# A change to a kernel

A Trainium2 kernel in raw Bass. Each change is traced through the code before it is run; then its result is given, and at the end why.

## The inputs

From the reference program:

~~~python
kernel_name = 'mk_decoder_postln_d1_seqx_r8_d9b96c'
~~~

The reference program's inputs, by name, type and shape:

~~~text
x: float32 [1, 1024, 128]
ctx_1024: float32 [1, 6404, 128]
L0_attn_U: float32 [128, 32]
L0_xattn_Wq: float32 [128, 128]
L0_xattn_bq: float32 [128]
L0_xattn_Wk: float32 [128, 128]
L0_xattn_bk: float32 [128]
L0_xattn_Wv: float32 [128, 128]
L0_xattn_bv: float32 [128]
L0_xattn_Wo: float32 [128, 128]
L0_xattn_bo: float32 [128]
L0_ffn_clip_x: float32 [1]
L0_ffn_clip_down: float32 [1]
L0_ffn_w_gate: float32 [352, 128]
L0_ffn_w_up: float32 [352, 128]
L0_ffn_w_down: float32 [128, 352]
~~~

## The kernel

This version passes the check below. Parts that the changes do not touch are left out, as marked.

~~~python
import math
from contextlib import ExitStack
import concourse.bass as bass
from concourse import mybir
F32 = mybir.dt.float32
BF16 = mybir.dt.bfloat16
I32 = mybir.dt.int32
ALU = mybir.AluOpType
ACT = mybir.ActivationFunctionType
AX = mybir.AxisListType
P = 128
D = 128
R = 32
T = 1024
TQ = T // P
HQ = 512
S = 6404
# ... lines 18 to 24 left out
G = 4
NG = H // G
# ... lines 27 to 33 left out
BU = 3
# ... lines 35 to 37 left out
NP = 8
# ... lines 39 to 46 left out
I = 352
IT = -(-I // P)
ISPANS = [(P, 0, 2), (I - 2 * P, 2, 3)]
EPS = 1e-5
QMAX = 127.0
ROUND = 1.5 * 2.0 ** 23
# ... lines 53 to 58 left out
EW = 512
EH = EW // 2
# ... lines 61 to 70 left out
def decoder_layer(nc, x, ctx_in, U, Wq, bq, Wk, bk, Wv, bv, Wo, bo, clip_x, clip_down,
                  w_gate, w_up, w_down, out, score_limit=SCORE_LIMIT):
    stack = ExitStack()
    with stack:
        def sb(name, shape, dt=F32):
            return stack.enter_context(nc.sbuf_tensor(name, shape, dt))
        def sem(name):
            return stack.enter_context(nc.semaphore(name))
# ... lines 79 to 81 left out
        ps = stack.enter_context(nc.psum_tensor("ps", [P, 8, 512], F32))
        ACC = [6, 7]
        ident = sb("ident", [P, P])
# ... lines 85 to 88 left out
        round_col = sb("round_col", [P, 1])
        unround_col = sb("unround_col", [P, 1])
# ... lines 91 to 96 left out
        wo_sb = sb("wo_sb", [D, D])
# ... lines 98 to 100 left out
        bv_sq = sb("bv_sq", [P, D])
        bo_bc = sb("bo_bc", [P, D])
        clips = sb("clips", [P, 2])
        sig = sb("sig", [P, 2])
        x_nat = sb("x_nat", [P, TQ, D])
        x_t = sb("x_t", [P, T])
        y_rhs = sb("y_rhs", [P, HQ])
        y_lhs = sb("y_lhs", [P, T])
# ... lines 109 to 111 left out
        o_t = sb("o_t", [P, T])
# ... lines 113 to 116 left out
        res = sb("res", [P, TQ, D])
        x1 = sb("x1", [P, TQ, D])
        x1_bo = sb("x1_bo", [P, TQ, D])
        x2 = sb("x2", [P, TQ, D])
        ctx_nat = sb("ctx_nat", [P, 4, CT, D])
        ctx_t = sb("ctx_t", [P, 3, CK])
        bias_rows = sb("bias_rows", [2, D])
        bias_turned = sb("bias_turned", [2, D])
# ... lines 125 to 130 left out
        bound = sb("bound", [1, D])
# ... lines 132 to 138 left out
        e_f = sb("e_f", [P, EW])
        e_u = sb("e_u", [P, EW])
        e_pow = sb("e_pow", [P, EW], I32)
        acc_sb = sb("acc_sb", [P, HQ])
# ... lines 143 to 149 stand in the diff
        shift_f = sb("shift_f", [16, 2, P])
        shift_parts = sb("shift_parts", [16, 3, P], BF16)
        w_gu = sb("w_gu", [P, 2, IT, D])
        w_dn = sb("w_dn", [P, I])
        w_gu_max = sb("w_gu_max", [P, 2, IT])
        w_gu_scale = sb("w_gu_scale", [P, 2, IT])
        w_gu_inv = sb("w_gu_inv", [P, 2, IT])
        w_dn_s = sb("w_dn_s", [P, 3])
        w_gu_q = sb("w_gu_q", [P, 2, IT, D], BF16)
        w_dn_q = sb("w_dn_q", [P, I], BF16)
        w_gu_t = sb("w_gu_t", [P, 2, I], BF16)
        w_dn_t = sb("w_dn_t", [P, IT, D], BF16)
# ... lines 162 to 164 left out
        act_s = sb("act_s", [P, 8])
        dn_s = sb("dn_s", [P, 1])
        gu_s = sb("gu_s", [P, 2, IT])
        xq_t = sb("xq_t", [P, T], BF16)
        probs_flat = probs.rearrange("p n u t -> p (n u t)")
        attn_e = probs_flat[:, (NP * BU * 512 - TQ * T):].rearrange("p (j t) -> p j t", j=TQ)
        kr = probs[:, 0].rearrange("p u t -> p (u t)").rearrange("p (k t) -> p k t", k=4)
        hq = k_parts.rearrange("p a b c -> p (a b c)")[:, 0:IT * T].rearrange("p (i t) -> p i t", i=IT)
        silu = attn_e[:, 0:IT, :]
# ... lines 174 to 180 stand in the diff
        w_turned, wo_loaded, x1_bo_ready = sem("w_turned"), sem("wo_loaded"), sem("x1_bo_ready")
        consts_ready = sem("consts_ready")
        dve_step, act_step, pool_step = sem("dve_step"), sem("act_step"), sem("pool_step")
        zeros_ready, ident_ready, y_consts_ready = sem("zeros_ready"), sem("ident_ready"), sem("y_consts_ready")
# ... lines 185 to 218 left out
        g_turned, g_shift_step = sem("g_turned"), sem("g_shift_step")
        w_t_made, w_t_copied = sem("w_t_made"), sem("w_t_copied")
        wo_pad_zeroed, wo_pad_loaded, den_sel_ready = (
# ... lines 222 to 236 stand in the diff
            sem("out_var"), sem("out_std"), sem("out_shift"), sem("out_act"), sem("out_dve"))
        out_written = sem("out_written")
        class Chain:
            def __init__(self, engine, semaphore):
                self.engine, self.semaphore, self.count = engine, semaphore, 0
            def step(self, instruction):
                self.count += 1
                instruction.then_inc(self.semaphore, 1)
                self.engine.wait_ge(self.semaphore, self.count)
# ... lines 246 to 249 left out
        def row_bc(ap):
            v = ap.rearrange("(a n) -> a n", a=1)
            return bass.AP(v.tensor, v.offset, [[0, P], [1, ap.shape[0]]])
# ... lines 253 to 272 left out
        def load_k(sp, slot, chunk, group, signal, counter=None, count=None):
            src = k_parts_dram[chunk, 0, group, :]
            rows = P // (NG * R2)
            starts = [[sp.snap(src.offset + n * (P * CK) + r * (rows * CK)) for r in range(R2)]
# ... lines 277 to 287 left out
        def load_q(sp, slot, half, group_rows, group, signal, counter=None, count=None, only=None,
                   shifts=True):
# ... lines 290 to 324 left out
        def general_shift_dve(dve):
            with dve.Fori(0, 2 * NG) as n:
# ... lines 327 to 342 left out
                dve.tensor_tensor(shift_f[:, 1, :], shift_f[:, 0, :], shift_parts[:, 0, :],
                                  ALU.subtract).then_inc(g_shift_step, 1)
# ... lines 345 to 347 left out
                dve.tensor_tensor(shift_parts[:, 2, :], shift_f[:, 1, :], shift_parts[:, 1, :],
                                  ALU.subtract).then_inc(g_shift_step, 1)
# ... lines 350 to 368 left out
        def _(sp):
# ... lines 370 to 402 left out
            sp.dma_start(wo_sb[:], Wo).then_inc(wo_loaded, 16)
# ... lines 404 to 447 left out
            for ph in range(PHASES):
# ... lines 449 to 454 left out
                for c in range(KS, NC):
                    load((ph + c) % KS, f0 + (c - KS + 1) * BPC, c, g)
                    if c - KS < 2 * len(Q_PARTS) and ph < PHASES - 1:
                        load_q(sp, 1 - ph % 2, (ph + 1) // NG, slice(32 * after, 32 * after + 32), after,
# ... lines 459 to 463 left out
                if ph:
                    half, g = divmod(ph - 1, NG)
                    sp.wait_ge(att_ready, ph)
                    for k in range(G):
                        sp.dma_start(o_t[32 * g + DH * k:32 * g + DH * k + DH, HQ * half:HQ * half + HQ],
                                     att_rows[32 * k:32 * k + DH, :]).then_inc(o_written, 16)
            sp.wait_ge(out_dve, 1)
            sp.dma_start(out_rows[:, HALF:TQ, :], res[:, HALF:TQ, :]).then_inc(out_written, 16)
            sp.wait_ge(out_written, 32)
        @block.gpsimd
        def _(pool):
            chain = Chain(pool, pool_step)
            chain.step(pool.memset(ident[:], 0.0))
            pool.affine_select(out=ident[:], in_=ident[:], compare_op=ALU.not_equal, fill=1.0, base=0,
                               pattern=[[-1, P]], channel_multiplier=1).then_inc(ident_ready, 1)
            pool.memset(eps_col[:], EPS)
            pool.memset(round_col[:], ROUND)
            pool.memset(unround_col[:], -ROUND)
            chain.step(pool.memset(last_rows[:], 1.0))
            pool.wait_ge(w_loaded, W_LOADS)
            for w, turned in ((wk_sb, wk_turned), (bias_rows, bias_turned)):
                for r in range(R2):
                    to = turned[:].rearrange("p (g r d i) -> p g r d i", g=NG, r=R2, i=G2)[:, :, r]
                    of = w[:].rearrange("p (g i r d) -> p g r d i", g=NG, r=R2, i=G2)[:, :, r]
                    pool.tensor_copy(to, of).then_inc(w_turned, 1)
            chain.step(pool.tensor_scalar(wq_sb[:], wq_sb[:], QSCALE, None, ALU.mult))
# ... lines 490 to 494 left out
            chain.step(pool.affine_select(out=last_rows[:], in_=last_rows[:], compare_op=ALU.is_ge,
                                          fill=0.0, base=LAST - P // G, pattern=[[-(P // G), G]],
                                          channel_multiplier=1))
            chain.step(pool.affine_select(out=last_rows[:], in_=last_rows[:], compare_op=ALU.is_ge,
                                          fill=0.0, base=P // G - 1, pattern=[[P // G, G]],
                                          channel_multiplier=-1))
            pool.memset(ones_sq[:], 1.0).then_inc(probs_ready, 2)
# ... lines 502 to 508 stand in the diff
                pool.wait_ge(k_mid_ready, n + 1)
                pool.tensor_tensor(k_parts[:, n % KP, 2, :], kr[:, n % 4, :], k_parts[:, n % KP, 1, :],
                                   ALU.subtract).then_inc(k_parts_ready, 1)
# ... lines 512 to 514 left out
            pool.tensor_copy(ident_bf[:], ident[:])
# ... lines 516 to 521 left out
            pool.tensor_tensor(q_parts[:, 1, 2, :], qr[:, 1, :], q_parts[:, 1, 1, :], ALU.subtract
# ... lines 523 to 528 left out
            pool.tensor_tensor(
                x1_bo[:], x1[:],
                bass.AP(bo_bc[:].tensor, bo_bc[:].offset, [list(bo_bc[:].ap[0]), [0, TQ], [1, D]]),
                ALU.add).then_inc(x1_bo_ready, 1)
            wait_values_copied(pool, NC - 1)
            wait_values_copied(pool, NC - 2)
            pool.tensor_tensor(v_all[:, NT - 1].rearrange("p (g k) d -> p g k d", k=G),
                               v_all[:, NT - 1].rearrange("p (g k) d -> p g k d", k=G),
                               bass.AP(last_rows[:].tensor, last_rows[:].offset,
                                       [list(last_rows[:].ap[0]), [0, NG], [1, G], [0, DH + 1]]),
                               ALU.mult).then_inc(v_ready, 1)
            def stage(slot, m, tile, head):
                pool.wait_ge(v_ready, 1)
                pool.wait_ge(values_done, m * VPC + VPC)
                pool.tensor_copy(
                    v_op[:, slot].rearrange("p j (h d) -> p j h d", h=G),
                    v_all[:, bass.ds(tile, CT), head:head + G, :]).then_inc(v_staged, 1)
            def powers(ph, c):
                pool.wait_ge(e_step, E_STEPS * (e_count(ph, c) - 1) + 2)
                pool.tensor_scalar(e_pow[:], e_low(e_t[:]), float(2 ** 23), float(EXP2_LEAD),
                                   ALU.mult, ALU.add).then_inc(e_pow_ready, 1)
            for ph in range(PHASES):
                for c in range(NC):
                    m = ph * NC + c
# ... lines 553 to 579 stand in the diff
            act.dma_start(u_sb[:], bass.AP(U.tensor, U.offset, [[R, D], [0, 4], [1, R]])
                          ).then_inc(u_loaded, 16)
            act.dma_start(wk_sb[:], Wk).then_inc(w_loaded, 16)
            act.dma_start(bias_rows[0:1, :], bk.rearrange("(a n) -> a n", a=1)).then_inc(w_loaded, 16)
# ... lines 584 to 588 left out
            act.activation(x_t[:, HQ:T], ps[:, 1, :], ACT.Copy).then_inc(x_t_act, 1)
# ... lines 590 to 599 left out
            def first_part(n):
# ... lines 601 to 606 left out
                act.activation(k_parts[:, n % KP, 0, :], ps[:, k_bank(n), 0:CK], ACT.Identity,
                               bias=bias_cols[:, 0:1]).then_inc(k_hi_ready, 1)
# ... lines 609 to 615 left out
            for j in range(TQ):
                act.wait_ge(dist_done, j + 1)
                act.activation(attn_e[:, j, :], ps[:, 0:2, :], ACT.Exp,
                               bias=neg_n[:, j:j + 1], scale=2.0,
# ... lines 620 to 626 left out
            act.activation(o_t[:, 0:HQ], ps[:, 2, :], ACT.Copy).then_inc(o_t_act, 1)
# ... lines 628 to 638 left out
            act.activation(rstd[:], mean_var[:, :, 1], ACT.Sqrt, bias=eps_col[:]).then_inc(std_ready, 1)
            act.wait_ge(shift_ready, 1)
            for j in range(X1_DVE, TQ):
                last = act.activation(x1[:, j, :], res[:, j, :], ACT.Identity,
                                      scale=rstd[:, j:j + 1], bias=shift[:, j:j + 1])
# ... lines 644 to 650 left out
            def first_query_part(half):
                act.wait_ge(q_made, half + 1)
                act.activation(q_parts[:, half, 0, :], ps[:, 2 + half, :], ACT.Identity,
                               bias=bias_cols[:, 1:2]).then_inc(q_hi_ready, 1)
# ... lines 655 to 670 left out
            act.activation(sig[:], clips[:], ACT.Exp, scale=-1.0).then_inc(sig_ready, 1)
            act.wait_ge(k_parts_ready, NC)
            def exponentials(b, count, columns=BU * 512):
                act.wait_ge(scores_done, count)
                bank = BU * (b % 2)
                act.activation(probs[:, b % NP].rearrange("p u t -> p (u t)")[:, 0:columns],
                               ps[:, bank:bank + BU, :].rearrange("p u t -> p (u t)")[:, 0:columns],
                               ACT.Exp, scale=1.0 / LOG2E).then_inc(probs_ready, 1)
# ... lines 679 to 692 left out
            def deviation(js, var, count, signal):
                act.wait_ge(var, count)
                act.activation(rstd[:, js], mean_var[:, js, 1], ACT.Sqrt, bias=eps_col[:]
                               ).then_inc(signal, 1)
            def row(target, j, source):
                return act.activation(target[:, j, :], source, ACT.Identity,
                                      scale=rstd[:, j:j + 1], bias=shift[:, j:j + 1])
            deviation(slice(0, 4), ln_var, 1, ln_std)
            act.wait_ge(values_done, V_AHEAD + VPC * NC * PHASES)
            act.wait_ge(acc_step, ACC_STEPS * (PHASES - 1))
            for half in range(2):
                cols = slice(EH * half, EH * half + EH)
                act.activation(acc_sb[:, cols], ps[:, ACC[0], cols], ACT.Copy).then_inc(acc_copied, 1)
            act.wait_ge(ln_shift, 1)
            for j in range(HALF):
                last = row(x2, j, res[:, j, :])
            last.then_inc(x2_act, 1)
            deviation(slice(4, 6), ln_var, 2, ln_std)
            deviation(slice(6, 8), ln_var, 3, ln_std)
            act.wait_ge(ln_shift, 2)
            for j in (4, 5):
                last = row(x2, j, ps[:, 3, P * (j - 4):P * (j - 4) + P])
            last.then_inc(x2_act, 1)
            act.preload_act_table(ACT.Silu)
            act.wait_ge(scale_ready, 1)
            act.wait_ge(x2_turned, 1)
            act.activation(x2_t[:, 0:EH], ps[:, 0, 0:EH], ACT.Identity, scale=act_s[:, 1:2],
                           bias=round_col[:]).then_inc(xr_ready, 1)
            act.wait_ge(x2_turned, 2)
            act.activation(x2_t[:, HQ:T], ps[:, 5, :], ACT.Identity, scale=act_s[:, 1:2],
                           bias=round_col[:]).then_inc(xr_ready, 1)
            act.wait_ge(gu_s_ready, 2)
            for u in SILU_ORDER:
                i, half, rows = FFN_UNITS[u]
                cols = slice(HQ * half, HQ * half + HQ)
                gate, up = FFN_BANKS[u]
                act.wait_ge(gu_done, 2 * u + 1)
                act.activation(silu[0:rows, i, cols], ps[0:rows, gate, :], ACT.Silu,
                               scale=gu_s[0:rows, 0, i:i + 1]).then_inc(silu_ready, 1)
                if u in POOL_UNITS:
                    act.wait_ge(gu_done, 2 * u + 2)
                    act.activation(h_f[0:rows, i, cols], ps[0:rows, up, :], ACT.Copy,
# ... lines 735 to 746 stand in the diff
                act.activation(o_s[:, a:b], ps[:, bank, 0:b - a], ACT.Identity, scale=dn_s[:]
                               ).then_inc(o_scaled_act, 1)
            deviation(slice(0, 4), out_var, 1, out_std)
            deviation(slice(4, 8), out_var, 2, out_std)
            act.wait_ge(out_shift, 1)
            for j in range(HALF):
                last = row(res, j, ps[:, 0, P * j:P * j + P])
            last.then_inc(out_act, 1)
            act.wait_ge(out_act, 1)
            act.dma_start(out_rows[:, 0:HALF, :], res[:, 0:HALF, :]).then_inc(out_written, 16)
        def spread(dve, tiles):
            for j, tile in tiles:
                last = dve.bn_stats(stats[:, j, :], tile)
            return last
        def moments(dve, js):
            for j in js:
                last = dve.bn_aggr(mean_var[:, j, :], stats[:, j, :])
            return last
        def normalise(dve, target, tiles):
            for j, tile in tiles:
                last = dve.tensor_scalar(target[:, j, :], tile, mean_var[:, j, 0:1],
                                         rstd[:, j:j + 1], ALU.subtract, ALU.mult)
            return last
        def res_rows(js):
            return [(j, res[:, j, :]) for j in js]
        def bank_rows(bank, js):
            return [(j, ps[:, bank, P * n:P * n + P]) for n, j in enumerate(js)]
        @block.vector
        def _(dve):
# ... lines 776 to 791 left out
            dve.tensor_scalar(bias_cols[:, 1:2], ps[:, 5, 1:2], QSCALE, None, ALU.mult
# ... lines 793 to 796 left out
            dve.tensor_copy(y_lhs[0:R, HQ:T], ps[0:R, 3, :])
            dve.tensor_copy(y_lhs[2 * R:3 * R, HQ:T], ps[2 * R:3 * R, 3, :]).then_inc(y_ready_dve, 1)
            def second_part(n):
# ... lines 800 to 802 left out
                dve.scalar_tensor_tensor(out=kr[:, n % 4, :], in0=ps[:, k_bank(n), 0:CK],
                                         scalar=bias_cols[:, 0:1], in1=k_parts[:, n % KP, 0, :],
                                         op0=ALU.add, op1=ALU.subtract).then_inc(k_r_ready, 1)
# ... lines 806 to 817 left out
            def ffn_weights(part):
# ... lines 819 to 845 left out
                elif part == 5:
# ... lines 847 to 850 left out
                    dve.memset(wo_pad[:], 0.0).then_inc(wo_pad_zeroed, 1)
# ... lines 852 to 861 left out
            dve.tensor_copy(o_t[:, HQ:T], ps[:, 3, :]).then_inc(o_t_dve, 1)
# ... lines 863 to 880 left out
            dve.scalar_tensor_tensor(out=shift[:], in0=mean_var[:, :, 0], scalar=-1.0, in1=rstd[:],
                                     op0=ALU.mult, op1=ALU.mult).then_inc(shift_ready, 1)
# ... lines 883 to 887 left out
            dve.tensor_copy(x_t[:, HQ:T], ps[:, 3, :]).then_inc(x1_t_dve, 1)
# ... lines 889 to 892 left out
            def second_query_part(half):
                dve.wait_ge(q_hi_ready, half + 1)
                dve.scalar_tensor_tensor(out=qr[:, half, :], in0=ps[:, 2 + half, :],
                                         scalar=bias_cols[:, 1:2], in1=q_parts[:, half, 0, :],
                                         op0=ALU.add, op1=ALU.subtract).then_inc(q_r_ready, 1)
# ... lines 898 to 925 left out
            dve.tensor_tensor(bo_bc[:], bo_bc[:], ps[:, 3, 0:D], ALU.add).then_inc(bo_ready, 1)
# ... lines 927 to 956 left out
            def take(ph, c):
                block = ph * BPP + c * BPC + E_BLOCK
                bank = BU * (block % 2) + BU - 1
# ... lines 960 to 971 left out
            def power(ph, c):
# ... lines 973 to 985 left out
                for n, cols in enumerate(halves):
                    dve.wait_ge(e_step, done + 6 + n + 1)
                    dve.wait_ge(e_pow_ready, e_count(ph, c))
                    dve.scalar_tensor_tensor(out=e_f[:, cols], in0=e_f[:, cols], scalar=e,
                                             in1=e_pow[:, cols].bitcast(F32), op0=ALU.add, op1=ALU.mult
                                             ).then_inc(e_step, 1)
                for n, cols in enumerate(halves):
                    dve.wait_ge(e_step, done + 8 + n + 1)
                    dve.scalar_tensor_tensor(
                        out=probs[:, block % NP, BU - 1, 512 - EW + cols.start:512 - EW + cols.stop],
                        in0=e_u[:, cols], scalar=b, in1=e_f[:, cols], op0=ALU.add, op1=ALU.mult
                        ).then_inc(e_probs, 1)
            def turn_acc():
                acc_chain.step(dve.transpose(acc_t[:].rearrange("p n d -> p (n d)"), acc_sb[:]))
                acc_chain.step(dve.reciprocal(att_rden[:], acc_t[:, :, DH]))
                acc_chain.step(dve.tensor_tensor(
                    acc_t[:, :, 0:DH], acc_t[:, :, 0:DH],
                    bass.AP(att_rden[:].tensor, att_rden[:].offset,
                            [list(att_rden[:].ap[0]), [1, HQ // R], [0, DH]]), ALU.mult))
# ... lines 1005 to 1018 left out
            dve.wait_ge(res_projected, 1)
            chain.step(dve.tensor_tensor(res[:, 0:HALF, :].rearrange("p j d -> p (j d)"), ps[:, 2, :],
                                         x1_bo[:, 0:HALF, :].rearrange("p j d -> p (j d)"), ALU.add))
            chain.step(spread(dve, res_rows(range(HALF))))
            moments(dve, range(HALF)).then_inc(ln_var, 1)
            def inverse(js, std, count):
                dve.wait_ge(std, count)
                chain.step(dve.reciprocal(rstd[:, js], rstd[:, js]))
            def shifted(js, signal):
                dve.scalar_tensor_tensor(out=shift[:, js], in0=mean_var[:, js, 0], scalar=-1.0,
                                         in1=rstd[:, js], op0=ALU.mult, op1=ALU.mult).then_inc(signal, 1)
            inverse(slice(0, 4), ln_std, 1)
            shifted(slice(0, 4), ln_shift)
            for half, cols in enumerate(halves):
# ... lines 1033 to 1043 stand in the diff
            moments(dve, (4, 5)).then_inc(ln_var, 1)
            def largest(column, tile, rows=P):
                return dve.tensor_reduce(gmax[0:rows, column:column + 1], tile, AX.X, ALU.max,
                                         apply_absolute_value=True)
            def on_diagonal(n, column, clip):
                dve.tensor_scalar(diag[:, n, :], ident[:], gmax[:, column:column + 1],
                                  sig[:, clip:clip + 1], ALU.mult, ALU.mult).then_inc(diag_ready, 1)
            dve.wait_ge(x2_act, 1)
            chain.step(largest(0, x2[:, 0:HALF, :].rearrange("p j d -> p (j d)")))
            on_diagonal(0, 0, 0)
            dve.wait_ge(res_projected, 3)
            chain.step(spread(dve, bank_rows(4, (6, 7))))
            moments(dve, (6, 7)).then_inc(ln_var, 1)
            inverse(slice(4, 6), ln_std, 2)
            shifted(slice(4, 6), ln_shift)
            inverse(slice(6, 8), ln_std, 3)
            normalise(dve, x2, bank_rows(4, (6, 7))).then_inc(x2_dve, 1)
            dve.wait_ge(x2_act, 2)
            dve.wait_ge(x2_dve, 1)
            chain.step(largest(1, x2[:, HALF:TQ, :].rearrange("p j d -> p (j d)")))
            on_diagonal(1, 1, 0)
            def scales(count, columns, at):
                dve.wait_ge(max_spread, count)
                chain.step(dve.tensor_reduce(act_s[:, at:at + 1], ps[:, 7, 0:columns], AX.X, ALU.max))
                dve.reciprocal(act_s[:, at + 1:at + 2], act_s[:, at:at + 1]).then_inc(scale_ready, 1)
            scales(2, 2 * P, 0)
            dve.wait_ge(scale_ready, 1)
# ... lines 1071 to 1076 stand in the diff
                chain.step(dve.tensor_scalar(xq_t[:, cols], x2_t[:, cols], ROUND, QMAX, ALU.subtract,
                                             ALU.min))
                dve.tensor_scalar(xq_t[:, cols], xq_t[:, cols], -QMAX - 1.0, None, ALU.max
                                  ).then_inc(xq_ready, 1)
            dve.wait_ge(gu_s_ready, 2)
            def largest_of(u):
                i, half, rows = FFN_UNITS[u]
                return largest(2 + u, h_f[0:rows, i, HQ * half:HQ * half + HQ], rows)
            for n, u in enumerate(DVE_UNITS):
                i, half, rows = FFN_UNITS[u]
                cols = slice(HQ * half, HQ * half + HQ)
# ... lines 1088 to 1092 left out
                dve.scalar_tensor_tensor(
                    out=h_f[0:rows, i, cols], in0=ps[0:rows, FFN_BANKS[u][1], :],
                    scalar=gu_s[0:rows, 1, i:i + 1], in1=silu[0:rows, i, cols],
                    op0=ALU.mult, op1=ALU.mult).then_inc(h_ready, 1)
                dve.wait_ge(h_ready, n + 1)
                largest_of(u)
            dve.wait_ge(h_made_pool, 2)
            chain.step(largest_of(POOL_UNITS[1]))
            chain.step(dve.tensor_reduce(gmax[:, 8:9], gmax[:, 2:8], AX.X, ALU.max))
# ... lines 1102 to 1140 stand in the diff
            shifted(slice(0, 4), out_shift)
            inverse(slice(4, 8), out_std, 2)
            normalise(dve, res, bank_rows(1, (4, 5)))
            normalise(dve, res, bank_rows(5, (6, 7))).then_inc(out_dve, 1)
        @block.tensor
        def _(pe):
            def zeros_into(bank, count=1):
                for _ in range(count):
                    last = pe.matmul(ps[:, bank, :], zeros_bf[:, 0:P], zeros_bf[:], start=True, stop=True)
                return last
            pe.wait_ge(zeros_ready, 1)
            zeros_into(7, 8)
            pe.wait_ge(ident_ready, 1)
            pe.wait_ge(x_loaded, 16)
            for half in range(2):
                for j in range(4 * half, 4 * half + 4):
                    last = pe.transpose(ps[:, half, P * (j % 4):P * (j % 4) + P], x_nat[:, j, :], ident[:])
                last.then_inc(x_turned, 1)
            def turn(n):
# ... lines 1160 to 1162 left out
                for j in range(CT):
                    last = pe.transpose(ps[:, turn_bank(n), P * j:P * j + P], ctx_nat[:, n % 4, j, :],
                                        ident[:])
# ... lines 1166 to 1186 left out
            pe.transpose(ps[:, 5, 0:2], bias_turned[:], ident[0:2, 0:2]).then_inc(bias_made, 1)
# ... lines 1188 to 1267 left out
            pe.matmul(ps[:, 3, 0:D], bv_sq[:], wo_sb[:], start=True, stop=True).then_inc(bo_turned, 1)
# ... lines 1269 to 1272 left out
            pe.transpose(ps[0:1, 2, 0:P], kq_max[:, 2:3], ident[:]).then_inc(bound_made, 1)
# ... lines 1274 to 1276 left out
            zeros_into(ACC[1]).then_inc(scores_done, AHEAD)
# ... lines 1278 to 1298 left out
            def score(kslot, q, bank, j, k, a):
                i, r = divmod(k, R2)
                return pe.matmul(ps[a:a + P // G, bank, :],
                                 k_op[W2 * r:W2 * r + KR, kslot, i, P * j + a:P * j + a + P // G],
                                 q_op[W2 * r:W2 * r + KR, q, i, :], start=True, stop=True,
                                 skip_group_check=True)
# ... lines 1305 to 1330 left out
            def chunk(ph, c, i=None, reach=0):
# ... lines 1332 to 1340 left out
                for s in range(LAST_BPC if c == NC - 1 else BPC):
# ... lines 1342 to 1350 left out
                    if m == 0:
                        if s == 0:
                            wait_values_copied(pe, NC - 1)
                            zeros_into(ACC[0]).then_inc(values_done, V_AHEAD)
# ... lines 1355 to 1366 left out
                    elif c == 1:
# ... lines 1368 to 1371 left out
                        if s:
                            values(slot, f - BPC, s - 1, False, count=2 if s == 2 else 1, first=s == 1)
# ... lines 1374 to 1395 left out
            for j in range(HALF):
                last = pe.matmul(ps[:, 2, P * j:P * j + P], o_t[:, P * j:P * j + P], wo_sb[:],
                                 start=True, stop=True)
            last.then_inc(res_projected, 1)
# ... lines 1400 to 1403 left out
            def added(bank, tile, rows):
                pe.matmul(ps[:, bank, 0:rows * D], ident[:],
                          tile.rearrange("p j d -> p (j d)"), start=True, stop=False,
                          skip_group_check=True)
            pe.wait_ge(x1_bo_ready, 1)
            added(3, x1_bo[:, 4:6, :], 2)
            added(4, x1_bo[:, 6:8, :], 2)
# ... lines 1411 to 1430 stand in the diff
                return last
            def spread_max(n, to):
                pe.wait_ge(diag_ready, n + 1)
                pe.matmul(ps[:, 7, to:to + P], ones_sq[:], diag[:, n, :], start=True, stop=True
                          ).then_inc(max_spread, 1)
            pe.wait_ge(x2_act, 1)
# ... lines 1437 to 1443 stand in the diff
            spread_max(1, P)
            zeros_into(6, 8)
            for u, (i, half, rows) in enumerate(FFN_UNITS):
                pe.wait_ge(xq_ready, half + 1)
                if u == 4:
                    pe.wait_ge(h_ready, 1)
                if u == 5:
                    pe.wait_ge(up_ready, 1)
                for n in range(2):
                    pe.matmul(ps[0:rows, FFN_BANKS[u][n], :], w_gu_t[:, n, i * P:i * P + rows],
                              xq_t[:, HQ * half:HQ * half + HQ], start=True, stop=True).then_inc(gu_done, 1)
            pe.wait_ge(h_ready, 2)
            pe.wait_ge(up_ready, 2)
# ... lines 1457 to 1482 stand in the diff
HALF = TQ // 2
FFN_ROWS = [min(P, I - i * P) for i in range(IT)]
FFN_UNITS = [(i, half, FFN_ROWS[i]) for half in range(2) for i in range(IT)]
# ... lines 1486 to 1489 left out
DOWN = [(2, 0, HQ), (3, HQ, HQ + EH), (4, HQ + EH, T)]
# ... lines 1491 to 1493 left out
def kernel(**inputs):
# ... lines 1495 to 1505 left out
    args.append(nc.dram_tensor("out_0_dram", (1, T, D), F32, kind="ExternalOutput").ap())
# ... lines 1507 to 1509 left out
~~~

## The check

Each version is built for the chip and then run in the instruction-level simulator with its race detector on. The run must end, and the outputs must be finite and agree with the reference within bounds. A version can fail by a data race, a semaphore race, a deadlock, NaN or inf, wrong values, a read of memory that it has not written, or a refusal by the build. The simulator fills memory that was never written with NaN and refuses most reads of bytes that still belong to an earlier tile.

## Change 1, to the kernel above

~~~diff
--- before.py
+++ after.py
@@ -143,7 +143,8 @@
         acc_t = sb("acc_t", [P, HQ // R, R])
         att_rden = sb("att_rden", [P, HQ // R])
         att_rows = sb("att_rows", [P, HQ])
-        den_sel = sb("den_sel", [P, G, 32])
+        den_sel = sb("den_sel", [P, G])
+        rden = sb("rden", [P, 2, 2, G])
         wo_pad = sb("wo_pad", [P, D])
         row_max = sb("row_max", [P, 4, G])
         chunk_max = sb("chunk_max", [P, 4, G])
@@ -174,7 +175,7 @@
         h_f = attn_e[:, IT:2 * IT, :]
         x2_t = attn_e[:, 2 * IT, :]
         o_s = attn_e[:, 2 * IT + 1, :]
-        rden, att = attn_e[:, 0, 0:HQ], attn_e[:, 0, HQ:T]
+        att = attn_e[:, 0, 0:HQ]
         x_loaded, u_loaded, w_loaded, ffn_w_loaded = (
             sem("x_loaded"), sem("u_loaded"), sem("w_loaded"), sem("ffn_w_loaded"))
         ctx_loaded = [sem(f"ctx_loaded{i}") for i in range(4)]
@@ -222,15 +223,16 @@
             sem("wo_pad_zeroed"), sem("wo_pad_loaded"), sem("den_sel_ready"))
         res_projected, ln_var, ln_std, ln_shift = (
             sem("res_projected"), sem("ln_var"), sem("ln_std"), sem("ln_shift"))
-        acc_copied, acc_summed, den_spread, att_scaled = (
-            sem("acc_copied"), sem("acc_summed"), sem("den_spread"), sem("att_scaled"))
+        acc_copied, acc_summed, den_turned, rden_ready, rden_spread, att_scaled = (
+            sem("acc_copied"), sem("acc_summed"), sem("den_turned"), sem("rden_ready"),
+            sem("rden_spread"), sem("att_scaled"))
         x2_act, x2_dve, x2_turned = sem("x2_act"), sem("x2_dve"), sem("x2_turned")
         diag_ready, max_spread, scale_ready = sem("diag_ready"), sem("max_spread"), sem("scale_ready")
         xr_ready, xq_ready, gu_s_ready = sem("xr_ready"), sem("xq_ready"), sem("gu_s_ready")
         gu_done, silu_ready, h_ready = (
             sem("gu_done"), sem("silu_ready"), sem("h_ready"))
         up_ready, h_made_pool = sem("up_ready"), sem("h_made_pool")
-        h_act, h_pool, hq_ready, dn_s_ready = sem("h_act"), sem("h_pool"), sem("hq_ready"), sem("dn_s_ready")
+        h_act, hr_ready, hq_ready, dn_s_ready = sem("h_act"), sem("hr_ready"), sem("hq_ready"), sem("dn_s_ready")
         down_done, o_scaled_act, o_scaled_dve, out_turned = (
             sem("down_done"), sem("o_scaled_act"), sem("o_scaled_dve"), sem("out_turned"))
         out_var, out_std, out_shift, out_act, out_dve = (
@@ -502,7 +504,7 @@
             pool.memset(v_all[:, :, :, DH:DH + 1], 1.0)
             chain.step(pool.memset(den_sel[:], 0.0))
             pool.affine_select(out=den_sel[:], in_=den_sel[:], compare_op=ALU.not_equal, fill=1.0, base=-DH,
-                               pattern=[[-32, G], [0, 32]], channel_multiplier=1).then_inc(den_sel_ready, 1)
+                               pattern=[[-32, G]], channel_multiplier=1).then_inc(den_sel_ready, 1)
             def lower_parts(n):
                 pool.wait_ge(k_r_ready, n + 1)
                 pool.tensor_copy(k_parts[:, n % KP, 1, :], kr[:, n % 4, :]).then_inc(k_mid_ready, 1)
@@ -553,27 +555,12 @@
                     stage(m % 2, m, c * CT, ph % NG * G)
                     if c != 1 and c < NC - 1:
                         powers(ph, c)
-            pool.wait_ge(scale_ready, 1)
-            for rows, a, b in ISPANS:
-                pool.tensor_scalar(gu_s[0:rows, :, a:b], w_gu_scale[0:rows, :, a:b],
-                                   act_s[0:rows, 0:1], None, ALU.mult).then_inc(gu_s_ready, 1)
             for n, u in enumerate(POOL_UNITS):
                 i, half, rows = FFN_UNITS[u]
                 cols = slice(HQ * half, HQ * half + HQ)
                 pool.wait_ge(up_ready, n + 1)
                 pool.tensor_tensor(h_f[0:rows, i, cols], h_f[0:rows, i, cols], silu[0:rows, i, cols], ALU.mult
                                    ).then_inc(h_made_pool, 1)
-            pool.wait_ge(scale_ready, 2)
-            rows = FFN_ROWS[2]
-            for half in range(2):
-                cols = slice(HQ * half, HQ * half + HQ)
-                chain.step(pool.tensor_scalar(h_f[0:rows, 2, cols], h_f[0:rows, 2, cols],
-                                              act_s[0:rows, 3:4], ROUND, ALU.mult, ALU.add))
-                pool.tensor_scalar(hq[0:rows, 2, cols], h_f[0:rows, 2, cols], ROUND, QMAX,
-                                   ALU.subtract, ALU.min).then_inc(h_pool, 1)
-                if half == 0:
-                    pool.tensor_scalar(dn_s[:], w_dn_s[:, 1:2], act_s[:, 2:3], None, ALU.mult
-                                       ).then_inc(dn_s_ready, 1)
         @block.scalar
         def _(act):
             chain = Chain(act, act_step)
@@ -735,12 +722,17 @@
                                    scale=gu_s[0:rows, 1, i:i + 1]).then_inc(up_ready, 1)
             act.preload_act_table(ACT.Sqrt)
             act.wait_ge(scale_ready, 2)
-            for half in range(2):
-                cols = slice(HQ * half, HQ * half + HQ)
-                chain.step(act.activation(h_f[:, 1, cols], h_f[:, 1, cols], ACT.Identity,
-                                          scale=act_s[:, 3:4], bias=round_col[:]))
-                act.activation(hq[:, 1, cols], h_f[:, 1, cols], ACT.Identity, bias=unround_col[:]
-                               ).then_inc(h_act, 1)
+            def round_h(i, half):
+                rows, cols = FFN_ROWS[i], slice(HQ * half, HQ * half + HQ)
+                act.activation(h_f[0:rows, i, cols], h_f[0:rows, i, cols], ACT.Identity,
+                               scale=act_s[0:rows, 3:4], bias=round_col[0:rows, :]).then_inc(hr_ready, 1)
+            round_h(1, 0)
+            round_h(2, 0)
+            act.wait_ge(hr_ready, 1)
+            act.activation(hq[:, 1, 0:HQ], h_f[:, 1, 0:HQ], ACT.Identity, bias=unround_col[:]
+                           ).then_inc(h_act, 1)
+            round_h(1, 1)
+            round_h(2, 1)
             act.wait_ge(dn_s_ready, 1)
             for n, (bank, a, b) in enumerate(DOWN[0:2]):
                 act.wait_ge(down_done, n + 1)
@@ -1033,11 +1025,14 @@
                 dve.wait_ge(acc_copied, half + 1)
                 dve.tensor_tensor(acc_sb[:, cols], acc_sb[:, cols], ps[:, ACC[1], cols], ALU.add
                                   ).then_inc(acc_summed, 1)
+            for half in range(2):
+                dve.wait_ge(den_turned, half + 1)
+                dve.reciprocal(rden[:, half], ps[:, half, 0:2 * G].rearrange("p (n k) -> p n k", k=G)
+                               ).then_inc(rden_ready, 1)
             for half, cols in enumerate(halves):
-                dve.wait_ge(den_spread, half + 1)
+                dve.wait_ge(rden_spread, half + 1)
                 dve.wait_ge(acc_summed, half + 1)
-                chain.step(dve.reciprocal(rden[:, cols], ps[:, half, 0:EH]))
-                dve.tensor_tensor(att[:, cols], acc_sb[:, cols], rden[:, cols], ALU.mult
+                dve.tensor_tensor(att[:, cols], acc_sb[:, cols], ps[:, half, EH:HQ], ALU.mult
                                   ).then_inc(att_scaled, 1)
             dve.wait_ge(res_projected, 2)
             chain.step(spread(dve, bank_rows(3, (4, 5))))
@@ -1071,6 +1066,9 @@
             dve.wait_ge(x2_turned, 1)
             chain.step(dve.tensor_scalar(x2_t[:, EH:HQ], ps[:, 1, 0:EH], act_s[:, 1:2], ROUND, ALU.mult,
                                          ALU.add))
+            for rows, a, b in ISPANS:
+                dve.tensor_scalar(gu_s[0:rows, :, a:b], w_gu_scale[0:rows, :, a:b],
+                                  act_s[0:rows, 0:1], None, ALU.mult).then_inc(gu_s_ready, 1)
             for half in range(2):
                 cols = slice(HQ * half, HQ * half + HQ)
                 dve.wait_ge(xr_ready, half + 1)
@@ -1102,39 +1100,38 @@
             on_diagonal(2, 8, 1)
             scales(3, P, 2)
             dve.wait_ge(scale_ready, 2)
-            def rounded(half):
-                cols = slice(HQ * half, HQ * half + HQ)
-                chain.step(dve.tensor_scalar(h_f[:, 0, cols], h_f[:, 0, cols], act_s[:, 3:4], ROUND,
-                                             ALU.mult, ALU.add))
-            def clipped(half):
-                cols = slice(HQ * half, HQ * half + HQ)
-                chain.step(dve.tensor_scalar(hq[:, 0, cols], h_f[:, 0, cols], ROUND, QMAX,
+            chain.step(dve.tensor_scalar(h_f[:, 0, :], h_f[:, 0, :], act_s[:, 3:4], ROUND,
+                                         ALU.mult, ALU.add))
+            dve.tensor_scalar(dn_s[:], w_dn_s[:, 1:2], act_s[:, 2:3], None, ALU.mult).then_inc(dn_s_ready, 1)
+            def clipped(i, half):
+                rows, cols = FFN_ROWS[i], slice(HQ * half, HQ * half + HQ)
+                chain.step(dve.tensor_scalar(hq[0:rows, i, cols], h_f[0:rows, i, cols], ROUND, QMAX,
                                              ALU.subtract, ALU.min))
-                dve.tensor_scalar(hq[:, 0, cols], hq[:, 0, cols], -QMAX - 1.0, None, ALU.max)
-            def clipped_others(half):
-                cols = slice(HQ * half, HQ * half + HQ)
-                dve.wait_ge(h_act, half + 1)
-                dve.tensor_scalar(hq[:, 1, cols], hq[:, 1, cols], QMAX, -QMAX - 1.0, ALU.min, ALU.max)
-                rows = FFN_ROWS[2]
-                dve.wait_ge(h_pool, half + 1)
-                dve.tensor_scalar(hq[0:rows, 2, cols], hq[0:rows, 2, cols], -QMAX - 1.0, None, ALU.max
-                                  ).then_inc(hq_ready, 1)
-            rounded(0)
-            clipped(0)
-            rounded(1)
-            clipped_others(0)
-            clipped(1)
-            clipped_others(1)
+                return dve.tensor_scalar(hq[0:rows, i, cols], hq[0:rows, i, cols], -QMAX - 1.0, None, ALU.max)
+            clipped(0, 0)
+            dve.wait_ge(hr_ready, 2)
+            clipped(2, 0)
+            dve.wait_ge(h_act, 1)
+            dve.tensor_scalar(hq[:, 1, 0:HQ], hq[:, 1, 0:HQ], QMAX, -QMAX - 1.0, ALU.min, ALU.max
+                              ).then_inc(hq_ready, 1)
+            clipped(0, 1)
+            dve.wait_ge(hr_ready, 3)
+            clipped(1, 1)
+            dve.wait_ge(hr_ready, 4)
+            clipped(2, 1).then_inc(hq_ready, 1)
+            dve.wait_ge(out_turned, 1)
+            spread(dve, bank_rows(0, range(HALF))[0:2])
             dve.wait_ge(dn_s_ready, 1)
             dve.wait_ge(down_done, 3)
             bank, a, b = DOWN[2]
             dve.tensor_scalar(o_s[:, a:b], ps[:, bank, 0:b - a], dn_s[:], None, ALU.mult
                               ).then_inc(o_scaled_dve, 1)
-            dve.wait_ge(out_turned, 1)
-            chain.step(spread(dve, bank_rows(0, range(HALF))))
+            dve.wait_ge(out_turned, 2)
+            chain.step(spread(dve, bank_rows(0, range(HALF))[2:4]))
             moments(dve, range(HALF)).then_inc(out_var, 1)
             dve.wait_ge(out_turned, 3)
             spread(dve, bank_rows(1, (4, 5)))
+            dve.wait_ge(out_turned, 4)
             chain.step(spread(dve, bank_rows(5, (6, 7))))
             moments(dve, range(HALF, TQ)).then_inc(out_var, 1)
             inverse(slice(0, 4), out_std, 1)
@@ -1411,20 +1408,39 @@
             pe.wait_ge(den_sel_ready, 1)
             for half in range(2):
                 pe.wait_ge(acc_summed, half + 1)
-                pe.matmul(ps[:, half, 0:EH], den_sel[:].rearrange("p k i -> p (k i)"),
-                          acc_sb[:, EH * half:EH * half + EH], start=True, stop=True).then_inc(den_spread, 1)
+                for n in range(2):
+                    a = EH * half + P * n
+                    last = pe.matmul(ps[:, half, G * n:G * n + G], acc_sb[:, a:a + P], den_sel[:],
+                                     start=True, stop=True)
+                last.then_inc(den_turned, 1)
+            def spread_rden(half):
+                pe.wait_ge(rden_ready, half + 1)
+                for n in range(2):
+                    for k in range(G):
+                        column = rden[:, half, n, k:k + 1]
+                        last = pe.matmul(ps[32 * k:32 * k + 32, half, EH + P * n:EH + P * n + P],
+                                         bass.AP(column.tensor, column.offset, [list(column.ap[0]), [0, 32]]),
+                                         ident[:], start=True, stop=True, skip_group_check=True)
+                last.then_inc(rden_spread, 1)
+            def project(j, source, rows, weights, stop):
+                return pe.matmul(ps[:, 3 + j // 6, P * (j % 2):P * (j % 2) + P],
+                                 source[0:rows, P * (j - HALF):P * (j - HALF) + P], weights[0:rows, :],
+                                 start=False, stop=stop, skip_group_check=True)
             pe.wait_ge(o_written, 16 * G * (PHASES - 1))
             pe.wait_ge(wo_pad_loaded, 16 * G)
-            for half in range(2):
-                rows = [(ps[:, 3 + half, P * n:P * n + P], EH * half + P * n) for n in range(2)]
-                for to, a in rows:
-                    pe.matmul(to, o_t[0:D - 32, HQ + a:HQ + a + P], wo_sb[0:D - 32, :], start=False,
-                              stop=False, skip_group_check=True)
-                pe.wait_ge(att_scaled, half + 1)
-                for to, a in rows:
-                    last = pe.matmul(to, att[:, a:a + P], wo_pad[:], start=False, stop=True,
-                                     skip_group_check=True)
-                last.then_inc(res_projected, 1)
+            others = o_t[:, HQ:T]
+            project(4, others, D - 32, wo_sb, False)
+            spread_rden(0)
+            spread_rden(1)
+            project(5, others, D - 32, wo_sb, False)
+            pe.wait_ge(att_scaled, 1)
+            project(4, att, P, wo_pad, True)
+            project(5, att, P, wo_pad, True).then_inc(res_projected, 1)
+            project(6, others, D - 32, wo_sb, False)
+            project(7, others, D - 32, wo_sb, False)
+            pe.wait_ge(att_scaled, 2)
+            project(6, att, P, wo_pad, True)
+            project(7, att, P, wo_pad, True).then_inc(res_projected, 1)
             def turn_x2(bank, js):
                 for n, j in enumerate(js):
                     last = pe.transpose(ps[:, bank, P * n:P * n + P], x2[:, j, :], ident[:])
@@ -1437,7 +1453,7 @@
             turn_x2(0, (0, 1))
             turn_x2(1, (2, 3)).then_inc(x2_turned, 1)
             spread_max(0, 0)
-            zeros_into(6, 5)
+            zeros_into(6, 4)
             pe.wait_ge(x2_act, 2)
             pe.wait_ge(x2_dve, 1)
             turn_x2(5, range(HALF, TQ)).then_inc(x2_turned, 1)
@@ -1457,26 +1473,33 @@
             added(0, x2[:, 0:4, :], 4)
             added(1, x2[:, 4:6, :], 2)
             added(5, x2[:, 6:8, :], 2)
-            zeros_into(7, 8)
             spread_max(2, 0)
             zeros_into(6, 9)
-            for n, (bank, a, b) in enumerate(DOWN):
-                pe.wait_ge(hq_ready, a // HQ + 1)
+            def project_down(n):
+                bank, a, b = DOWN[n]
                 for i, rows in enumerate(FFN_ROWS):
                     last = pe.matmul(ps[:, bank, 0:b - a], w_dn_t[0:rows, i, :], hq[0:rows, i, a:b],
                                      start=(i == 0), stop=(i == IT - 1))
                 last.then_inc(down_done, 1)
-            def turned_back(bank, js):
-                for n, j in enumerate(js):
-                    last = pe.matmul(ps[:, bank, P * n:P * n + P], o_s[:, P * j:P * j + P], ident[:],
+            def turned_back(bank, first, js):
+                for j in js:
+                    last = pe.matmul(ps[:, bank, P * (j - first):P * (j - first) + P],
+                                     o_s[:, P * j:P * j + P], ident[:],
                                      start=False, stop=True, skip_group_check=True)
                 last.then_inc(out_turned, 1)
+            pe.wait_ge(hq_ready, 1)
+            project_down(0)
+            zeros_into(6, 3)
             pe.wait_ge(o_scaled_act, 1)
-            turned_back(0, range(HALF))
+            turned_back(0, 0, (0, 1))
+            pe.wait_ge(hq_ready, 2)
+            project_down(1)
+            project_down(2)
+            turned_back(0, 0, (2, 3))
             pe.wait_ge(o_scaled_act, 2)
-            turned_back(1, (4, 5))
+            turned_back(1, 4, (4, 5))
             pe.wait_ge(o_scaled_dve, 1)
-            turned_back(5, (6, 7))
+            turned_back(5, 6, (6, 7))
 W_LOADS = 16 * 5
 FFN_LOADS = 16 * 7
 ACC_STEPS = 5
~~~

### Trace

1. The hunks in order.
- `den_sel` shrinks to `[P, G]`; new tensor `rden` `[P, 2, 2, G]`.
- `att` moves to `attn_e[:, 0, 0:HQ]`.
- New semaphores `den_turned`, `rden_ready`, `rden_spread`, `hr_ready`; `den_spread` and `h_pool` go.
- Pool: one-dimensional `affine_select` pattern.
- Pool loses `gu_s`, the rounding of `h_f[:, 2]` and `dn_s`.
- Act: `round_h` four times, one unrounding into `hq[:, 1, 0:HQ]`.
- DVE: reciprocal from banks 0, 1 into `rden`; `att` multiplies by `ps[:, half, EH:HQ]`.
- DVE takes `gu_s`.
- DVE: clipping rewritten, takes `dn_s`; bank 0 statistics split around the `o_s` write; `out_turned` waits 1 to 4.
- PE: denominators turned, `spread_rden`, `project` into banks 3, 4.
- PE: `zeros_into(6, 4)`.
- PE: `zeros_into(7, 8)` removed; down projection interleaved with `turned_back` on banks 0, 1, 5.

2. Denominator values. The select fills 1.0 where p − 32k − DH = 0, so `den_sel[p, k]` picks row 32k + DH. For half 0, n 0 (a = 0) the matmul writes `ps[t, 0, k]` = `acc_sb[32k+DH, t]`; for half 1, n 1 (a = 384) it writes columns 4:8 of bank 1. The second `start=True` clears bits only, so columns 0:4 keep their data. The reciprocal reads columns 0:8 as (n k), after `dve.wait_ge(den_turned, half + 1)`. In `spread_rden` the stationary operand repeats `rden[t, half, n, k]` over 32 columns against `ident`, so `ps[32k+m, half, 256+128n+t]` = 1/den of head k, token 256·half+128n+t. That is the column order of `acc_sb[:, cols]`. Outputs start at partitions 0, 32, 64, 96, all column-tile positions. Whether a stationary operand may step 0 the Trainium skill does not say; this stays an open risk of refusal.

3. Banks 0 and 1 in that section. PE writes bank 0 columns 256:512 after `pe.wait_ge(rden_ready, 1)`, which the reciprocal that reads bank 0 increments. `spread_rden(1)` waits for 2 likewise. DVE reads bank 0 after `rden_spread` 1, while PE is in bank 1 or 3. Do `turn_x2(0, ...)` and `turn_x2(1, ...)` overwrite banks 0, 1 too early? PE has passed `pe.wait_ge(att_scaled, 2)` first, which closes it.

4. `project`. `3 + j // 6` gives 3, 3, 4, 4 for j = 4..7; columns `P * (j % 2)` give 0, 128, 0, 128; source columns 0, 128, 256, 384. These match the old `rows`. All use `start=False` onto the bits that `added(3, ...)` and `added(4, ...)` set; the new `start=True` matmuls land in banks 0, 1 only. `res_projected` reaches 2 after bank 3's last write and 3 after bank 4's, as `dve.wait_ge(res_projected, 2)` and 3 expect. `att` is overwritten by `silu[:, 0]` only behind `gu_done`, which PE raises after these matmuls in program order.

5. `gu_s` and `dn_s` on DVE. Both read `act_s` after `dve.wait_ge(scale_ready, 1)` and `(scale_ready, 2)`; `w_gu_scale` and `w_dn_s` are written in lines left out. `gu_s_ready` still reaches 2 and `dve.wait_ge(gu_s_ready, 2)` stays. Pool's removed waits were on `scale_ready`; its remaining product waits `up_ready`, raised by Act after its own `gu_s_ready` wait.

6. Rounding. `hr_ready` counts 1: (1,0), 2: (2,0), 3: (1,1), 4: (2,1). DVE waits 2 before `clipped(2, 0)`, 3 before `clipped(1, 1)`, 4 before `clipped(2, 1)`: each matches. Act reads `h_f[:, 1, 0:HQ]` after `act.wait_ge(hr_ready, 1)`. Slice 2 uses 352 − 256 = 96 rows throughout. `hq_ready` 1 follows slices 0, 2, 1 of half 0; 2 follows half 1. Inside `clipped` the `chain.step` separates write and re-read.

7. Removed `zeros_into(7, 8)`. `spread_max(2, 0)` has `start=True` and waits `diag_ready` 3, which DVE raises after `scales(2, ...)` has read bank 7. `scales(3, P, 2)` reads only the 128 columns just written. Bank 6 fillers follow the `h_ready` and `up_ready` waits.

8. Counts of the tail. `down_done`: 1 bank 2, 2 bank 3, 3 bank 4. `out_turned`: 1 for (0,1), 2 for (2,3), 3 for (4,5), 4 for (6,7). Is there a cycle? PE needs `hq_ready` 2, raised before DVE's `out_turned` 1 wait; PE needs `o_scaled_dve`, which DVE raises after `down_done` 3, and PE gives that before it waits. No cycle forms. Columns `P * (j - first)` give 0, 128 then 256, 384 in bank 0, matching `bank_rows`. `o_s[:, 0:512]` is complete at `o_scaled_act` 1.

9. Bank 0 in the tail. DVE:
`dve.wait_ge(out_turned, 1)`
`spread(dve, bank_rows(0, range(HALF))[0:2])`
reads `ps[:, 0, 0:256]` on all 128 partitions, with no increment on either `bn_stats`. PE, after raising `out_turned` 1:
`pe.wait_ge(hq_ready, 2)`, `project_down(1)`, `project_down(2)`, `turned_back(0, 0, (2, 3))`
and the last writes `ps[:, 0, 256:512]`. Is that write ordered after the two reads? `hq_ready` 2 comes from `clipped(2, 1)`, which stands before the `spread` on DVE, so it says nothing about them. `o_scaled_dve` is the first DVE increment after the `spread`, and PE waits for it only before `turned_back(5, ...)`. Is the write ordered before the reads? DVE has waited for `out_turned` 1 only; the wait for 2 comes later. No line orders the pair either way.

10. Do the disjoint columns save it? The Trainium skill, page "PSUM — Partial Sum Buffer", states that a TensorE write and a VectorE read in one bank and quadrant collide even at different columns, and that guards must go by bank and quadrant, not by address. Both accesses span all four quadrants of bank 0. Six matmuls stand between the wait and the write, but that is delay, not ordering. In the old code DVE waited until all four rows of bank 0 were turned back, so the pair is new.

11. Remaining reads. Bank 1 is read after `out_turned` 3 and bank 5 after the new wait for 4, so PE has finished each. `moments(dve, range(HALF))` follows a `chain.step` on the last `bn_stats`. Act's bank 0 reads wait `out_shift`, raised after both DVE spreads.

12. Weighing. Values, counts and waits hold in steps 2 to 8 and 11. A refusal of the zero-step stationary operand would come first, but no printed line or stated rule forbids it. The unordered pair of steps 9 and 10 rests on printed lines and is unordered on every schedule: DVE's reads of bank 0 columns 0:256 against PE's `turned_back(0, 0, (2, 3))`. The forecast is a PSUM bank conflict reported as a data race.

Verdict before the run: it fails with a data race (chance of passing: 24 in 100).

### Result

The version failed with a data race.

~~~text
PsumBankConflict: PSUM bank conflict (core 0): DVE READ(ps) and the earlier PE WRITE(ps) both use PSUM bank 0, partitions 0-31, and nothing orders them: the earlier instruction is PE instruction #10886 and engine DVE is only synchronized with PE instructions through #10878.
Prior Instruction I-13922 :  PE Matmult out=[dt.float32@ps_set+384:[[4096, 128], [1, 128]]] in=[dt.float32@ident_set:[[128, 128], [1, 128]], dt.float32@probs_set+11648:[[12288, 128], [1, 128]]] start_tensor_calc=False stop_tensor_calc=True tile_size=(128, 128) tile_position=(0, 0)  update:S[out_turned]++1
Current Instruction I-6444 : DVE BNStats wait:S[out_turned]>=1 out=[dt.float32@stats_set:[[48, 128], [1, 6]]] in=[dt.float32@ps_set:[[4096, 128], [1, 128]]] 
~~~

## Trying a fix

Step 9 found this fault, and step 10 its rule. `ps_set+384` is tile 3 of `turned_back(0, 0, (2, 3))`; the BNStats from `ps_set` is tile 0, waiting only for `out_turned` 1. PE must wait until both early reads finish.

~~~diff
--- before.py
+++ after.py
@@ -239,4 +239,5 @@
             sem("out_var"), sem("out_std"), sem("out_shift"), sem("out_act"), sem("out_dve"))
         out_written = sem("out_written")
+        out_spread = sem("out_spread")
         class Chain:
             def __init__(self, engine, semaphore):
@@ -1121,5 +1122,5 @@
             clipped(2, 1).then_inc(hq_ready, 1)
             dve.wait_ge(out_turned, 1)
-            spread(dve, bank_rows(0, range(HALF))[0:2])
+            spread(dve, bank_rows(0, range(HALF))[0:2]).then_inc(out_spread, 1)
             dve.wait_ge(dn_s_ready, 1)
             dve.wait_ge(down_done, 3)
@@ -1496,4 +1497,5 @@
             project_down(1)
             project_down(2)
+            pe.wait_ge(out_spread, 1)
             turned_back(0, 0, (2, 3))
             pe.wait_ge(o_scaled_act, 2)
~~~

The second `bn_stats` raises `out_spread` after both reads, and PE waits for it before writing bank 0 again. No cycle arises: DVE needs only `hq_ready` 2 and `out_turned` 1 behind it, and PE has already given what those require. The later reads wait for `out_turned` 2, 3 and 4. One more semaphore is a small risk; a fault in the tail that this one hid weighs more. Chance of passing: 87 in 100.

The patched version passed the check.

The run confirms that ordering DVE's two early reads before PE's next write to bank 0 removes the conflict; the patched version was not run on a chip. It cures the fault and gives up the overlap of those reads with that write. "PE must wait" is too strong: DVE could wait for `out_turned` 2. "DVE needs only `hq_ready` 2" is false: DVE raises that itself, after waiting on Act's `h_act` and `hr_ready`. Those need nothing that PE does after its new wait, so no cycle arises all the same.

## Why change 1 failed

The Trainium skill, "PSUM — Partial Sum Buffer", gives the rule: two engines in one bank and quadrant collide even at disjoint columns. By that page a chip is harmed when the two overlap in time: status 1004 and mostly wrong reads. Before the change one `turned_back(0, range(HALF))` raised `out_turned` after all four rows, which protected the reads.

The trace in hindsight. Steps 9 and 10 decided it, and they hold. The last sentence of step 7 is too wide: it holds for `zeros_into(6, 9)` and `zeros_into(6, 3)`, but `zeros_into(6, 4)` and `zeros_into(6, 8)` stand before the `h_ready` and `up_ready` waits. The doubt of step 2 over the zero-step stationary operand is settled for the build and the simulator, which accepted it in the patched version. Step 5 rested on left-out lines for the writers of `w_gu_scale` and `w_dn_s`, and said so. Step 7 leaned, without saying so, on left-out `FFN_BANKS` and `DVE_UNITS`, which decide when bank 6 is last read; the later fillers also stand behind `spread_max(2, 0)`, whose wait for `diag_ready` 3 follows DVE's loop over `DVE_UNITS`.

To carry over. When a group of matmuls into one PSUM bank is split so that a reader can start on the first columns, check whether PE still writes other columns of that bank and quadrant while the reader runs; either a semaphore orders the two or the later part goes to another bank or to other quadrants.
